# A change to a kernel

A Trainium2 kernel in raw Bass. Each change is traced through the code before it is run; then its result is given, and at the end why.

## The inputs

From the reference program:

~~~python
kernel_name = 'mk_vit_tower_postln_d1_tok_img256_r4_55465c'
~~~

The reference program's inputs, by name, type and shape:

~~~text
x: float32 [4, 1, 1024, 64]
L0_tok_d_gamma_batched: float32 [1024, 1024]
L0_tok_Wq: float32 [64, 64]
L0_tok_bq: float32 [64]
L0_tok_Wk: float32 [64, 64]
L0_tok_bk: float32 [64]
L0_tok_Wv: float32 [64, 64]
L0_tok_bv: float32 [64]
L0_tok_Wo: float32 [64, 64]
L0_tok_bo: float32 [64]
L0_tok_prelu_a: float32 []
L0_attn_W_in: float32 [64, 256]
L0_attn_b_in: float32 [256]
L0_attn_W_conv: float32 [128, 128]
L0_attn_b_conv: float32 [128]
L0_attn_A_log: float32 [128, 16]
L0_attn_W_bc: float32 [128, 32]
L0_attn_b_bc: float32 [32]
L0_attn_W_dt: float32 [128, 128]
L0_attn_b_dt: float32 [128]
L0_attn_W_out: float32 [128, 64]
L0_attn_b_out: float32 [64]
L0_ffn_route_id: int32 [64]
L0_ffn_Wi: float32 [128, 64]
L0_ffn_bi: float32 [128]
L0_ffn_Wr: float32 [2, 16, 128, 128]
L0_ffn_br: float32 [2, 16, 128]
L0_ffn_Ws: float32 [2, 1, 128, 128]
L0_ffn_bs: float32 [2, 1, 128]
L0_ffn_Wo: float32 [64, 128]
L0_ffn_bo: float32 [64]
~~~

## The kernel

This version passes the check below. Parts that the changes do not touch are left out, as marked.

~~~python
from collections import namedtuple
from contextlib import ExitStack
import concourse.bass as bass
from concourse import mybir
F32 = mybir.dt.float32
BF16 = mybir.dt.bfloat16
I32 = mybir.dt.int32
ALU = mybir.AluOpType
ACT = mybir.ActivationFunctionType
AX = mybir.AxisListType
P = 128
IMAGES = 4
T = 1024
D = 64
INNER = 128
STATES = 16
HID = 128
EXPERTS = 16
LAYERS = 2
HALF = T // 2
TILES = T // P
GROUPS = 64
GROUPS_IMG = GROUPS // IMAGES
GROUP = T // GROUPS_IMG
STEPS = STATES
# ... lines 26 to 34 left out
TOTAL = 2 * STATES * IMAGES
# ... lines 36 to 40 left out
FIRST_WORK_USES, WORK_USES = 12, 22
# ... lines 42 to 44 left out
USE_YT, USE_OUT1, USE_VAR1, USE_F0, USE_L1, USE_L2, USE_OUT2, USE_VAR2, USE_ROWS = 0, 2, 3, 4, 6, 8, 10, 11, 12
TAIL_USES = 13
TAIL_SETUP = 3
EARLY, LATE = 0, 1
RESIDUAL, REST, WHOLE = range(3)
TAIL_FILL = {
# ... lines 51 to 54 left out
    (14, LATE): ((USE_OUT2, REST),), (15, LATE): ((USE_VAR2, WHOLE),), (17, EARLY): ((USE_ROWS, WHOLE),),
}
ACT_TAIL = {4: USE_OUT1, 5: USE_VAR1, 6: USE_F0, 7: USE_F0 + 1, 14: USE_OUT2, 15: USE_VAR2, 17: USE_ROWS}
DVE_TAIL = {2: USE_YT, 3: USE_YT + 1, 6: USE_VAR1, 8: USE_L1, 11: USE_L1 + 1, 12: USE_L2, 13: USE_L2 + 1, 16: USE_VAR2}
TAIL_FROM = {
    USE_OUT1: (USE_YT, USE_YT + 1), USE_L1: (USE_F0,), USE_L1 + 1: (USE_F0 + 1,), USE_L2: (USE_L1,),
    USE_L2 + 1: (USE_L1 + 1,), USE_OUT2: (USE_L2, USE_L2 + 1),
}
# ... lines 63 to 71 stand in the diff
BIAS_ROWS = 96
BIAS_STEPS = 6
PACK = [
    ("w_q", D), ("w_k", P), ("wvb", P), ("wo_tok", D), ("w_main_t", 2 * D), ("w_conv", INNER), ("b_main", 1),
    ("b_conv", 1), ("bo_tok", 1), ("prelu_a", 1), ("eps", 1), ("a_log", STATES),
    ("ident", P), ("w_gate", INNER), ("b_gate", 1), ("w_bc", 2 * STATES), ("b_bc", 1),
    ("w_dt", INNER), ("b_dt", 1), ("w_out_t", INNER), ("b_out", 1), ("w_i", HID), ("b_i", 1),
# ... lines 79 to 86 left out
def vit_layer(nc, xT, gammaT, packed, routed_w, route, out):
    with ExitStack() as ctx:
# ... lines 89 to 97 left out
        group_w = sb("group_w", [P, GROUPS_IMG, LAYERS, HID])
# ... lines 99 to 106 left out
        onehot = sb("onehot", [BIAS_ROWS, GROUPS], BF16)
        bias_w = sb("bias_w", [BIAS_ROWS, LAYERS * HID], BF16)
        route_ok = sb("route_ok", [1, 2, GROUPS])
        route_x = sb("route_x", [1, GROUPS], I32)
        w_out_c = sb("w_out_c", [P, D])
        w_o_c = sb("w_o_c", [P, D])
# ... lines 113 to 131 left out
        y_t = sb("y_t", [P, T])
        ln_x = sb("ln_x", [P, HALF])
        ln_q = sb("ln_q", [P, HALF])
        h1T = sb("h1T", [P, HALF])
        ln_y = sb("ln_y", [P, HALF])
        res = sb("res", [P, HALF])
        f = sb("f", [P, T])
        yg = f
# ... lines 140 to 145 left out
        acc_y = ps("acc_y", [P, T])
        slot = ps("decay", [P, T])
        work = ps("work", [P, T])
        acc_r = ps("acc_r", [P, HALF])
        tail = ps("tail", [P, HALF])
        bc_dram = nc.dram_tensor("bc_dram", (IMAGES, 2 * STATES, T), F32, kind="Internal").ap()
        def const(name, rows=P, row0=0):
            at, cols = PACK_AT[name]
            return pack[row0:row0 + rows, at:at + cols]
        ident = const("ident")
# ... lines 156 to 167 left out
        s_rt = sem("route_steps")
# ... lines 169 to 171 left out
        s_gw = [sem(f"group_weights_loaded_{g}") for g in range(2)]
        work_full = sem("work_full")
        work_read = sem("work_read")
        tail_full = sem("tail_full")
        tail_read = sem("tail_read")
# ... lines 177 to 180 left out
        half_y_read = [sem(f"y_of_half_{g}_read") for g in range(2)]
# ... lines 182 to 185 left out
        half_out = [sem(f"normed_of_half_{g}_ready") for g in range(2)]
# ... lines 187 to 196 left out
        s_bias = sem("biases_split")
# ... lines 198 to 209 left out
        scan_done = sem("half_scans_done")
        c_loaded = [sem(f"c_row_loaded_{i}") for i in range(3)]
        hc_ready = sem("halves_of_hc_ready")
        hc_used = sem("halves_of_hc_used")
        y_read = sem("y_read")
        ln_sq = sem("ln_squared")
        ln_log = sem("ln_log_steps")
        ln_out = sem("ln_out")
        rows_ready = sem("rows_ready")
        stored = sem("out_stored")
        PHASES = range(-1, IMAGES + 2)
        def parts(p, n):
            k = STEPS * p + n
            if 0 <= p < IMAGES and p in SPLIT:
                return [(2 * k, 2 * k + 1), (2 * k + 1, 2 * k + 2)]
            return [(2 * k, 2 * k + 2)]
        def last_steps(p, n, i):
# ... lines 227 to 235 stand in the diff
            head = p + 1 if p + 1 < IMAGES else None
            following = p + 2 if p + 2 < IMAGES else None
            return head, following, STEPS * p + n
        def scanned(k):
            return 0 <= k < STEPS * IMAGES
# ... lines 241 to 276 left out
        def gate_at(b):
            if b == 0:
                return slot, slot_full, slot_read, 8
            return work, work_full, work_read, work_use(b, 18)
        def dt_use(b):
            return work_use(b, 10 if b == 0 else 20)
# ... lines 283 to 293 stand in the diff
            _, full, _, before = tail_at(b, use)
            return full, before + 1
        def tail_taken(b, use):
            _, _, read, before = tail_at(b, use)
            return read, before + 1
        block = ctx.enter_context(nc.Block())
        @block.sync
        def _(sp):
            sp.dma_start(x_in[0:D, :], xT[0]).then_inc(s_x, 16)
            sp.dma_start(gam[:, 0, :], gammaT[0:P, :]).then_inc(s_gam[0], 16)
            for j in range(1, TILES):
                sp.dma_start(gam[:, j, :], gammaT[j * P:(j + 1) * P, :]).then_inc(s_gam[j], 16)
            sp.dma_start(expert_w[:, :, 0:EXPERTS, :], routed_w).then_inc(s_rw, 16)
            sp.wait_ge(first_full, 4)
            sp.dma_start(x_in[0:D, :], xT[1]).then_inc(s_x, 16)
            def rows(k, row0):
# ... lines 310 to 312 left out
                first, s = HALF * (n // TILES), 2 * (n % TILES)
# ... lines 314 to 317 left out
            def load_c(k):
                if k >= 3:
                    sp.wait_ge(hc_ready, 2 * (k - 2))
                sp.dma_start(into(c_row, k), rows(k, STATES)).then_inc(c_loaded[k % 3], 16)
            def load_b(k):
                b, n = k // STEPS, k % STEPS
                if n == 0:
                    sp.wait_ge(bc_stored, 64 * (b + 1))
                if k >= 3:
                    for q in begun(2 * (k - 3), 2 * (k - 2)):
                        sp.wait_ge(*ub_made(q))
                sp.dma_start(into(b_row, k), rows(k, 0)).then_inc(b_loaded[k % 3], 16)
# ... lines 330 to 333 left out
            def load_group(b, g):
                if b >= 1:
                    sp.wait_ge(*tail_filled(b - 1, USE_L2 + g // 8))
                sp.dma_start(group_w[:, g, :, :].unsqueeze(2), expert_w[:, :, bass.ds(chosen[g], 1), :])\
                    .then_inc(s_gw[g // 8], 16)
            def load_late_group(g):
# ... lines 340 to 345 stand in the diff
                    if head is not None and n == 11:
                        sp.wait_ge(side_read, side_use(head, SIDE_BC) + 1)
                        for i in range(4):
                            sp.dma_start(bc_dram[head, :, i * 256:(i + 1) * 256], bc[32 * i:32 * i + 32, :])\
# ... lines 350 to 354 left out
                    if n == STEPS - 1 and p + 3 < IMAGES:
                        if head == 0:
                            sp.wait_ge(next_full, 4)
                        else:
                            sp.wait_ge(side_full, side_use(head, SIDE_K1) + 1)
                        sp.dma_start(x_in[0:D, :], xT[p + 3]).then_inc(s_x, 16)
# ... lines 361 to 363 left out
                    if 0 <= p < ALONE and 4 <= n < 12:
                        if p == 0 and n == 4:
                            sp.wait_ge(s_rt, 6)
                            sp.wait_ge(s_cw, 3)
                        for g in (2 * n - 8, 2 * n - 7):
                            look_up_group(p, g)
# ... lines 370 to 383 stand in the diff
                    first = g * HALF + i * HALF // 2
                    sp.dma_start(out[ALONE, first:first + HALF // 2, :].rearrange("(c t) d -> t c d", t=P),
                                 half_res[g].rearrange("p (c i d) -> p i c d", d=D, i=2)[:, i, :, :]).then_inc(stored, 16)
            sp.wait_ge(stored, 32 * ALONE + 64)
        @block.tensor
        def _(pe):
# ... lines 390 to 393 left out
            nc.tensor.matmul(tail[:, 0:D], const("wvb", D), const("wo_tok", D), start=True, stop=True)\
                .then_inc(tail_full, 1)
            def folded_weights():
                pe.wait_ge(tail_read, 1)
                nc.tensor.matmul(tail[:, 192:192 + INNER], const("w_main_t"), const("w_conv"), start=True, stop=True)
                nc.tensor.matmul(tail[:, 320:321], const("w_conv"), const("b_main"), start=True, stop=True)\
                    .then_inc(tail_full, 1)
            def keep_warm(bank, times):
                for _ in range(times):
                    nc.tensor.matmul(bank[:, 0:2 * INNER], gam[:, 0, 0:P], gam[:, 0, 0:2 * INNER], start=True, stop=True)
            def keys(i, bank):
                return nc.tensor.matmul(bank, const("w_k"), x_in[:, i * HALF:(i + 1) * HALF], start=True, stop=True)
            def queries(bank):
                for i in range(2):
                    mm = nc.tensor.matmul(bank[D * i:D * i + D, :], const("w_q"), x_in[:, i * HALF:(i + 1) * HALF],
                                          start=True, stop=True)
                return mm
            def values(bank):
                for c in range(TILES):
                    mm = nc.tensor.matmul(bank[:, c * D:(c + 1) * D], x_in[:, c * P:(c + 1) * P], wvo[:, :],
# ... lines 414 to 434 left out
            def side_projection(b, use):
                pe.wait_ge(side_read, side_use(b, use))
                if use == SIDE_Q:
                    pe.wait_ge(s_x, 16 * (b + 2))
                    mm = queries(acc_r)
                elif use == SIDE_V:
                    mm = values(acc_r)
                else:
                    mm = keys(use == SIDE_K1, acc_r[:, :])
# ... lines 444 to 458 left out
            def retention(b, j):
# ... lines 460 to 465 left out
                for i in range(2):
                    mm = nc.tensor.matmul(acc_r[D * i:D * i + D, :], v_sb[:, j, :],
# ... lines 468 to 486 left out
            def from_xc(b):
                pe.wait_ge(work_read, conv_use(b) + 2)
                for i in range(4):
                    mm = nc.tensor.matmul(acc_r[32 * i:32 * i + 32, 0:256], const("w_bc"),
# ... lines 491 to 497 left out
            def states_out(q):
# ... lines 499 to 503 left out
                if job.state == 0 and job.image:
                    pe.wait_ge(y_read, job.image)
                for c in range(job.halves * TILES // 2):
                    at, to = job.at % 6 * HALF + c * P, job.first + c * P
                    mm = nc.tensor.matmul(acc_y[:, to:to + P], hc[:, at:at + P], ident,
                                          start=(job.state == 0 and c % 4 == 0), stop=(job.state == STATES - 1),
                                          is_transpose=True, skip_group_check=True)
                mm.then_inc(hc_used, job.halves)
            def begin_tail(b, use):
                _, _, read, before = tail_at(b, use)
                pe.wait_ge(read, before)
            def residual(b, use):
                begin_tail(b, use)
                source = hT[:, b % 2, :] if use == USE_OUT1 else h1T[:, :]
                nc.tensor.matmul(tail_at(b, use)[0], const("centre"), source, start=True, stop=False,
# ... lines 519 to 576 stand in the diff
                                     skip_group_check=True)
            def half_layer(g, layer, i, bank, columns):
                if layer == 0:
                    pe.wait_ge(s_lw[g], 16 * 8)
                pe.wait_ge(half_f_ready[g][i], F_IN if layer == 0 else F_L1)
                first = GROUPS_IMG * ALONE + 8 * g + 4 * i
                nc.tensor.matmul(bank[:, columns].rearrange("p (g t) -> p g t", t=GROUP),
# ... lines 584 to 586 left out
                for e in range(4):
                    at = columns.start + e * GROUP
                    mm = nc.tensor.matmul(bank[:, at:at + GROUP], late_w[:, 8 * g + 4 * i + e, layer, :],
                                          half_f[g][:, (4 * i + e) * GROUP:(4 * i + e + 1) * GROUP],
                                          start=False, stop=True, skip_group_check=True)
                mm.then_inc(half_full[g], 1)
            def half_tail(g, part):
                bank_a, bank_b, bank_c = half_banks(g)
# ... lines 595 to 604 stand in the diff
                            at = g * HALF + i * HALF // 2 + c * P
                            mm = nc.tensor.transpose(bank[:, c * P:(c + 1) * P], y_t[:, at:at + P], ident)
                        mm.then_inc(full, 1)
                if part == "out1":
                    for i in range(2):
                        pe.wait_ge(half_f_ready[g][i], F_YG)
                        mm = nc.tensor.matmul(bank_c[D * i:D * i + D, chunk(0)], w_out_c[:, :], half_f[g][:, chunk(i)],
                                              start=False, stop=True, skip_group_check=True)
                    mm.then_inc(full, 1)
                if part == "var1":
                    pe.wait_ge(half_sq[g], 1)
                    nc.tensor.matmul(bank_a[:, chunk(0)], const("average"), half_q[g], start=True, stop=True)\
                        .then_inc(full, 1)
                if part == "f":
                    pe.wait_ge(half_out[g], 1)
                    for i, bank in enumerate((bank_a, bank_b)):
                        nc.tensor.matmul(bank[:, chunk(0)], const("w_i", D, D * i), half_h1[g][D * i:D * i + D, :],
                                         start=True, stop=True).then_inc(full, 1)
                if part == "layer1":
                    half_layer(g, 0, 0, bank_a, chunk(0))
                    half_layer(g, 0, 1, bank_b, chunk(0))
                    nc.tensor.matmul(bank_c[:, chunk(0)], const("centre"), half_h1[g], start=True, stop=False,
                                     skip_group_check=True)
# ... lines 628 to 630 left out
                if part == "out2":
                    for i in range(2):
                        pe.wait_ge(half_f_ready[g][i], F_L2)
                        mm = nc.tensor.matmul(bank_c[D * i:D * i + D, chunk(0)], w_o_c[:, :], half_f[g][:, chunk(i)],
# ... lines 635 to 638 left out
                    nc.tensor.matmul(bank_b[:, chunk(0)], const("average"), half_q[g], start=True, stop=True)\
                        .then_inc(full, 1)
                if part == "rows":
                    pe.wait_ge(half_out[g], 2)
                    for c in range(TILES // 4):
                        mm = nc.tensor.transpose(bank_a[:, c * P:(c + 1) * P], half_y[g][:, c * P:(c + 1) * P], ident)
                    mm.then_inc(full, 1)
            def centred_weights():
                pe.wait_ge(tail_read, 2)
# ... lines 648 to 652 left out
                mm = nc.tensor.matmul(tail[:, 257:258], const("centre"), const("b_o"), start=True, stop=True)
                mm.then_inc(tail_full, 1)
# ... lines 655 to 658 left out
            for p in range(-1, IMAGES):
                for n in range(STEPS):
                    head, following, k = step_of(p, n)
                    for b, m in last_steps(p, n, 0):
                        last_part(b, m, EARLY)
                    if head is not None and n + 1 < TILES:
                        scores(head, n + 1)
# ... lines 666 to 681 stand in the diff
                                half_tail(0, HALF_PE[2 * n + i])
                    if head is not None and n == 9:
                        conv_product(head)
                    if head is not None and n == 10:
# ... lines 686 to 692 left out
                    if p != ALONE:
                        for b, m in last_steps(p, n, 0):
                            last_part(b, m, LATE)
                    if head is not None and n == 9:
                        gate_product(head)
                    if p == -1 and n == 8:
# ... lines 699 to 727 stand in the diff
        def _(act):
            act.dma_start(pack[:, 0:PACK_FIRST], packed[:, 0:PACK_FIRST]).then_inc(s_pack, 16)
            act.dma_start(pack[:, PACK_FIRST:], packed[:, PACK_FIRST:]).then_inc(s_pack2, 16)
            act.preload_act_table_set("natural_log_exp_and_others")
            act.dma_start(route_i[:, :], route.partition_broadcast(BIAS_ROWS)).then_inc(s_route, 16)
            act.wait_ge(s_pack, 16)
            nc.scalar.activation(neg_a[:, :], const("a_log"), ACT.Exp).then_inc(s_ea, 1)
            at = PACK_AT["bo_tok"][0]
            nc.scalar.activation(neg_ba[:, :], pack[:, at:at + 2], ACT.Copy, scale=-1.0).then_inc(s_neg, 1)
# ... lines 737 to 750 left out
            def fill_slot(q):
# ... lines 752 to 757 left out
                for at, halves in ((job.at, 1), (job.at + 1, 1)) if in_halves else ((job.at, job.halves),):
                    if at + halves > 2:
                        act.wait_ge(scan_done, at + halves - 2)
                    first = job.first + (at - job.at) * HALF
# ... lines 762 to 809 left out
            def gates(b):
                pair, full, read, before = gate_at(b)
                if b >= 2:
                    act.wait_ge(*tail_taken(b - 2, USE_YT + 1))
                for i in range(2):
                    at = slice(i * HALF, (i + 1) * HALF)
                    act.wait_ge(full, before + i + 1)
                    nc.scalar.activation(gate[:, b % 2, at], pair[:, at], ACT.Silu, bias=const("b_gate")).then_inc(read, 1)
            def softplus_parts(b):
                if b >= 2:
                    act.wait_ge(decay_ready, 2 * STEPS * (b - 1))
                    act.wait_ge(u_ready, b - 1)
                for i in range(2):
                    act.wait_ge(work_full, dt_use(b) + i + 1)
                    at = slice(i * HALF, (i + 1) * HALF)
                    nc.scalar.activation(delta[:, b % 2, at], work[:, at], ACT.Abs, bias=const("b_dt")).then_inc(sp_step, 1)
                    nc.scalar.activation(work[:, at], work[:, at], ACT.Relu, bias=const("b_dt")).then_inc(sp_step, 1)
            def softplus_curve(b):
                act.wait_ge(sp_step, 6 * b + 4)
# ... lines 829 to 842 stand in the diff
                    if count:
                        act.wait_ge(ln_out, count)
                    bias = b_c[:, 0:1] if use == USE_OUT1 else b_c[:, 1:2]
                    nc.scalar.activation(ln_q[:, :], bank[:, :], ACT.Square, bias=bias).then_inc(ln_sq, 1)
                    nc.scalar.activation(ln_x[:, :], bank[:, :], ACT.Identity, bias=bias)\
                        .then_inc(tail_taken(b, use)[0], 1)
                if use in (USE_VAR1, USE_VAR2):
                    count = 2 * b + (use == USE_VAR2)
                    act.wait_ge(*tail_filled(b, use))
                    nc.scalar.activation(bank[:, :], bank[:, :], ACT.Ln, bias=const("eps")).then_inc(ln_log, 1)
                    act.wait_ge(ln_log, 2 * count + 1)
                    nc.scalar.activation(bank[:, :], bank[:, :], ACT.Exp, scale=-0.5).then_inc(ln_log, 1)
                if use == USE_ROWS:
                    act.wait_ge(*tail_filled(b, use))
                    if b:
                        act.wait_ge(stored, 32 * b)
                    nc.scalar.activation(res[:, :], bank[:, :], ACT.Copy).then_inc(rows_ready, 1)
                    act.wait_ge(rows_ready, b + 1)
                    act.sem_inc(tail_taken(b, use)[0], 1)
                if use in RELUS:
                    i = (use - USE_L1) % 2
                    act.wait_ge(*tail_filled(b, use))
                    nc.scalar.activation(f[:, i * HALF:(i + 1) * HALF], bank[:, :], ACT.Relu)\
                        .then_inc(tail_taken(b, use)[0], 1)
                if use in (USE_F0, USE_F0 + 1):
                    i = use - USE_F0
                    act.wait_ge(*tail_filled(b, use))
                    nc.scalar.activation(f[:, i * HALF:(i + 1) * HALF], bank[:, :], ACT.Relu, bias=const("b_i"))\
                        .then_inc(tail_taken(b, use)[0], 1)
            def half_tail(g, part):
                bank_a, bank_b, bank_c = half_banks(g)
                full = half_full[g]
                if part == "y":
                    act.wait_ge(hc_used, 2 * STEPS * ALONE + STATES * (g + 1))
                    if g == 0:
                        act.wait_ge(*tail_filled(ALONE - 1, USE_YT + 1))
                    for i in range(2):
                        columns = slice(g * HALF + i * HALF // 2, g * HALF + (i + 1) * HALF // 2)
                        nc.scalar.activation(y_t[:, columns], acc_y[:, columns], ACT.Copy).then_inc(half_y_read[g], 1)
                if part in ("square1", "square2"):
                    second = part == "square2"
                    act.wait_ge(full, FULL_OUT2 if second else FULL_OUT1)
                    nc.scalar.activation(half_q[g], bank_c[:, chunk(0)], ACT.Square, bias=b_c[:, second:second + 1])\
                        .then_inc(half_sq[g], 1)
                    if second:
                        act.wait_ge(half_out[g], 1)
                    nc.scalar.activation(half_x[g], bank_c[:, chunk(0)], ACT.Identity, bias=b_c[:, second:second + 1])\
                        .then_inc(half_x_ready[g], 1)
                if part in ("log1", "log2"):
                    second = part == "log2"
                    bank = bank_b if second else bank_a
                    act.wait_ge(full, FULL_VAR2 if second else FULL_VAR1)
                    nc.scalar.activation(bank[:, chunk(0)], bank[:, chunk(0)], ACT.Ln, bias=const("eps"))\
                        .then_inc(half_log[g], 1)
                    act.wait_ge(half_log[g], 3 if second else 1)
                    nc.scalar.activation(bank[:, chunk(0)], bank[:, chunk(0)], ACT.Exp, scale=-0.5)\
                        .then_inc(half_log[g], 1)
                if part == "f":
                    for i, bank in enumerate((bank_a, bank_b)):
                        if g == 0 or i == 0:
                            act.wait_ge(full, FULL_F + i)
                            nc.scalar.activation(half_f[g][:, chunk(i)], bank[:, chunk(0)], ACT.Relu, bias=const("b_i"))\
                                .then_inc(half_f_ready[g][i], 1)
                if part in ("layer1", "layer2"):
                    second = part == "layer2"
                    for i, bank in enumerate((bank_a, bank_b)):
                        if g == 0 or i == 1:
                            act.wait_ge(full, (FULL_L2 if second else FULL_L1) + i)
                            nc.scalar.activation(half_f[g][:, chunk(i)], bank[:, chunk(second)], ACT.Relu)\
                                .then_inc(half_f_ready[g][i], 1)
                if part == "rows":
                    act.wait_ge(full, FULL_ROWS)
                    nc.scalar.activation(half_res[g], bank_a[:, chunk(0)], ACT.Copy).then_inc(half_rows[g], 1)
            first_evictions()
            for p in PHASES:
                for n in range(STEPS):
# ... lines 919 to 921 left out
                    for i, (start, end) in enumerate(parts(p, n)):
# ... lines 923 to 938 left out
                        if i == 0 and following is not None and head > 0 and n in SIDE_AT:
                            side_eviction(head, SIDE_AT[n])
                        for q in ended(start, end):
                            if JOBS[q].halves == 1 and JOBS[q].first == 0:
# ... lines 943 to 958 stand in the diff
                half_tail(1, "layer2")
                half_tail(1, "square2")
                half_tail(1, "log2")
                half_tail(1, "rows")
            end_of_program()
        @block.gpsimd
        def _(pool):
            def combine_weights():
# ... lines 967 to 973 left out
                for layer in range(LAYERS):
                    w = expert_w[:, layer, 0:EXPERTS, :]
                    nc.gpsimd.tensor_tensor(w, w, expert_w[:, layer, EXPERTS, :].unsqueeze(1)
                                            .broadcast_to([P, EXPERTS, HID]), ALU.add).then_inc(s_cw, 1)
# ... lines 978 to 1008 left out
        def _(dve):
# ... lines 1010 to 1116 left out
            def weight_scores(b, j):
# ... lines 1118 to 1124 left out
                if TILES * b + j >= 2:
                    dve.wait_ge(gv_done, TILES * b + j - 1)
# ... lines 1127 to 1134 left out
            def step_sizes(b):
                dve.wait_ge(sp_step, 6 * b + 6)
                for i in range(2):
                    at = slice(i * HALF, (i + 1) * HALF)
                    nc.vector.tensor_tensor(delta[:, b % 2, at], work[:, at], delta[:, b % 2, at], ALU.add)\
                        .then_inc(delta_ready, 1)
                dve.wait_ge(delta_ready, 2 * b + 2)
                dve.sem_inc(work_read, 2)
            def inputs(b):
# ... lines 1144 to 1151 stand in the diff
                    _, _, read, before = gate_at(b)
# ... lines 1153 to 1159 stand in the diff
                        .then_inc(tail_taken(b, use)[0], 1)
                if use in (USE_VAR1, USE_VAR2):
                    count = 2 * b + (use == USE_VAR2)
                    dve.wait_ge(ln_log, 2 * count + 2)
                    if use == USE_VAR1 and b:
                        dve.wait_ge(*tail_filled(b - 1, USE_OUT2))
                    if use == USE_VAR2 and b:
                        dve.wait_ge(*tail_filled(b - 1, USE_ROWS))
                    nc.vector.tensor_tensor(h1T[:, :] if use == USE_VAR1 else ln_y[:, :], ln_x[:, :], bank[:, :],
                                            ALU.mult).then_inc(ln_out, 1)
                    dve.wait_ge(ln_out, count + 1)
                    dve.sem_inc(tail_taken(b, use)[0], 1)
            def half_tail(g, part):
                bank_a, bank_b, bank_c = half_banks(g)
                full = half_full[g]
                if part == "y":
                    for i, bank in enumerate((bank_a, bank_b)):
                        dve.wait_ge(full, FULL_Y + i)
                        at = g * HALF + i * HALF // 2
                        nc.vector.tensor_tensor(half_f[g][:, chunk(i)], gate[:, ALONE % 2, at:at + HALF // 2],
                                                bank[:, chunk(0)], ALU.mult).then_inc(half_f_ready[g][i], 1)
                if part in ("var1", "var2"):
                    second = part == "var2"
                    bank = bank_b if second else bank_a
                    dve.wait_ge(half_log[g], 4 if second else 2)
                    dve.wait_ge(half_x_ready[g], 1 + second)
                    nc.vector.tensor_tensor((half_y if second else half_h1)[g], half_x[g], bank[:, chunk(0)], ALU.mult)\
                        .then_inc(half_out[g], 1)
                if part == "f":
                    dve.wait_ge(full, FULL_F + 1)
                    nc.vector.tensor_scalar(half_f[g][:, chunk(1)], bank_b[:, chunk(0)], const("b_i"), 0.0, ALU.add, ALU.max)\
                        .then_inc(half_f_ready[g][1], 1)
                if part in ("layer1", "layer2"):
                    second = part == "layer2"
                    dve.wait_ge(full, FULL_L2 if second else FULL_L1)
                    nc.vector.tensor_scalar(half_f[g][:, chunk(0)], bank_a[:, chunk(second)], 0.0, None, ALU.max)\
                        .then_inc(half_f_ready[g][0], 1)
            for p in PHASES:
                for n in range(STEPS):
# ... lines 1199 to 1205 left out
                    for i, (start, end) in enumerate(parts(p, n)):
                        for q in ended(start, end):
                            if q:
                                scan_job(q)
# ... lines 1210 to 1215 stand in the diff
                        prelu(head)
                    if head == 0 and n == 11:
                        next_evictions((0, 1, 2))
                    if head is not None and n == 12:
                        step_sizes(head)
                    if head is not None and n == 13:
# ... lines 1222 to 1224 left out
                    if p != ALONE:
                        for b, m in last_steps(p, n, 0):
                            last_part(b, m)
                    if p == -1 and n == 8:
                        routes()
                        centred_weights()
                        split_biases()
# ... lines 1232 to 1237 stand in the diff
                half_tail(1, "layer2")
                half_tail(1, "var2")
            end_of_program()
def kernel(**inputs):
# ... lines 1242 to 1286 left out
    for layer in range(LAYERS):
# ... lines 1288 to 1309 left out
~~~

## The check

Each version is built for the chip and then run in the instruction-level simulator with its race detector on. The run must end, and the outputs must be finite and agree with the reference within bounds. A version can fail by a data race, a semaphore race, a deadlock, NaN or inf, wrong values, a read of memory that it has not written, or a refusal by the build. The simulator fills memory that was never written with NaN and refuses most reads of bytes that still belong to an earlier tile. The race detector takes semaphore waits and drains, with what follows from them, as order. Queue order serves between TensorE's matmuls and transposes, except in the row-tile case below; on another engine it does not order a compute instruction's write after an earlier compute instruction's read, whatever the distance. It also counts as data races, when nothing orders them, two engines on one PSUM bank and 32-partition quadrant, reads included; two matmuls from different row tiles of one tiling mode into one bank and quadrant; and two Pool instructions in which different Q7 cores both read or both write the same 16 partitions, the cores being counted from each operand's start partition. A wait on an engine's compute instruction covers its earlier compute instructions. Most reads of SBUF or PSUM bytes last written under another tensor's name are refused, padding included.

## Change 1, to the kernel above

~~~diff
--- before.py
+++ after.py
@@ -63,9 +63,23 @@
 ALONE = IMAGES - 1
 LAST_STEPS = 19
 RELUS = (USE_L1, USE_L1 + 1, USE_L2, USE_L2 + 1)
-HALF_PE = {20: "y", 21: "out1", 22: "var1", 24: "f", 25: "layer1", 27: "layer2", 28: "out2", 29: "var2", 31: "rows"}
-HALF_ACT = {20: "y", 22: "square1", 23: "log1", 24: "f", 26: "layer1", 28: "layer2", 29: "square2", 30: "log2", 31: "rows"}
-HALF_DVE = {21: "y", 23: "var1", 30: "var2"}
+BESIDE = ALONE - 1
+BESIDE_TAIL = (USE_YT, USE_OUT1, USE_F0, USE_L1, USE_L2, USE_OUT2, USE_VAR2, USE_ROWS)
+BESIDE_WORK = (USE_YT + 1, USE_VAR1, USE_F0 + 1, USE_L1 + 1, USE_L2 + 1)
+BESIDE_PE = {
+    5: (USE_YT, USE_YT + 1), 7: (USE_OUT1,), 9: (USE_VAR1,), 12: (USE_F0, USE_F0 + 1), 14: (USE_L1,), 15: (USE_L1 + 1,),
+    16: (USE_L2,), 17: (USE_L2 + 1,), 19: (USE_OUT2,), 21: (USE_VAR2,), 24: (USE_ROWS,),
+}
+BESIDE_Y = 3
+BESIDE_ACT = {
+    7: (USE_OUT1,), 9: (USE_VAR1,), 12: (USE_F0, USE_F0 + 1), 14: (USE_L1,), 15: (USE_L1 + 1,), 16: (USE_L2,),
+    17: (USE_L2 + 1,), 19: (USE_OUT2,), 21: (USE_VAR2,), 24: (USE_ROWS,),
+}
+BESIDE_DVE = {5: (USE_YT,), 6: (USE_YT + 1,), 11: (USE_VAR1,), 23: (USE_VAR2,)}
+BESIDE_STORE = 13
+HALF_PE = {21: "y", 22: "out1", 24: "var1", 27: "f", 29: "layer1", 31: "layer2"}
+HALF_ACT = {19: "y", 22: "square1", 24: "log1", 27: "f", 29: "layer1", 31: "layer2"}
+HALF_DVE = {21: "y", 26: "var1"}
 FULL_Y, FULL_OUT1, FULL_VAR1, FULL_F, FULL_L1, FULL_L2, FULL_OUT2, FULL_VAR2, FULL_ROWS = 1, 3, 4, 5, 7, 9, 11, 12, 13
 F_YG, F_IN, F_L1, F_L2 = 1, 2, 3, 4
 WARM_FROM, WARM_TO = 2, 20
@@ -227,9 +241,7 @@
             steps = []
             if i == 0 and 0 <= p - 2 < ALONE - 1 and n + STEPS < LAST_STEPS:
                 steps.append((p - 2, n + STEPS))
-            if p == ALONE:
-                steps += [(p - 1, m) for m in range(LAST_STEPS) if 2 + 8 * m // 5 == 2 * n + i]
-            elif i == 0 and 0 <= p - 1 < ALONE:
+            if i == 0 and 0 <= p - 1 < BESIDE:
                 steps.append((p - 1, n))
             return steps
         def step_of(p, n):
@@ -283,11 +295,16 @@
         def side_use(b, use):
             return use if b == 0 else 1 + SIDE_USES * (b - 1) + use
         def tail_at(b, use):
+            if b == BESIDE and use in BESIDE_WORK:
+                return (work[:, 0:HALF], work_full, work_read,
+                        FIRST_WORK_USES + WORK_USES * ALONE + BESIDE_WORK.index(use))
+            if b == BESIDE:
+                return tail[:, :], tail_full, tail_read, TAIL_SETUP + TAIL_USES * b + BESIDE_TAIL.index(use)
             return tail[:, :], tail_full, tail_read, TAIL_SETUP + TAIL_USES * b + use
         def half_banks(g):
             if g == 0:
                 return work[:, 0:HALF], work[:, HALF:T], acc_r[:, :]
-            return slot[:, HALF:T], tail[:, :], work[:, HALF:T]
+            return slot[:, HALF:T], tail[:, :], slot[:, 0:HALF]
         def chunk(i):
             return slice(i * HALF // 2, (i + 1) * HALF // 2)
         def tail_filled(b, use):
@@ -340,6 +357,11 @@
                 sp.wait_ge(work_read, work_use(ALONE, 2 * TILES))
                 sp.dma_start(late_w[:, g, :, :].unsqueeze(2), expert_w[:, :, bass.ds(chosen[g], 1), :])\
                     .then_inc(s_lw[g // 8], 16)
+            def store_rows(b):
+                sp.wait_ge(rows_ready, b + 1)
+                for g in range(2):
+                    sp.dma_start(out[b, g * HALF:(g + 1) * HALF, :].rearrange("(c t) d -> t c d", t=P),
+                                 res[:, :].rearrange("p (c i d) -> p i c d", d=D, i=2)[:, g, :, :]).then_inc(stored, 16)
             for p in PHASES:
                 for n in range(STEPS):
                     head, following, k = step_of(p, n)
@@ -370,14 +392,11 @@
                     if 0 <= p < ALONE and n >= 12:
                         for g in range(4 * n - 48, 4 * n - 44):
                             load_group(p, g)
-                    for i in range(len(parts(p, n))):
-                        for b, m in last_steps(p, n, i):
-                            if m == LAST_STEPS - 1:
-                                sp.wait_ge(rows_ready, b + 1)
-                                for g in range(2):
-                                    sp.dma_start(out[b, g * HALF:(g + 1) * HALF, :].rearrange("(c t) d -> t c d", t=P),
-                                                 res[:, :].rearrange("p (c i d) -> p i c d", d=D, i=2)[:, g, :, :])\
-                                        .then_inc(stored, 16)
+                    for b, m in last_steps(p, n, 0):
+                        if m == LAST_STEPS - 1:
+                            store_rows(b)
+                    if p == ALONE and n == BESIDE_STORE:
+                        store_rows(BESIDE)
             for g in range(2):
                 sp.wait_ge(half_rows[g], 1)
                 for i in range(2):
@@ -519,58 +538,62 @@
                                  skip_group_check=True)
             def last_part(b, n, half_step):
                 for use, part in TAIL_FILL.get((n, half_step), ()):
-                    bank = tail_at(b, use)[0]
                     if part == RESIDUAL:
                         residual(b, use)
-                        continue
-                    if part == WHOLE:
-                        begin_tail(b, use)
-                    if use in (USE_YT, USE_YT + 1):
-                        i = use - USE_YT
-                        pe.wait_ge(y_read, b + 1)
-                        for c in range(4 * i, 4 * i + 4):
-                            mm = nc.tensor.transpose(bank[:, (c % 4) * P:(c % 4 + 1) * P], y_t[:, c * P:(c + 1) * P],
-                                                     ident)
-                    elif use in (USE_OUT1, USE_OUT2):
-                        weights, source = (w_out_c, yg) if use == USE_OUT1 else (w_o_c, f)
-                        for i in range(2):
-                            mm = nc.tensor.matmul(bank[D * i:D * i + D, :], weights[:, :],
-                                                  source[:, i * HALF:(i + 1) * HALF],
-                                                  start=False, stop=True, skip_group_check=True)
-                    elif use in (USE_VAR1, USE_VAR2):
-                        pe.wait_ge(ln_sq, 2 * b + (1 if use == USE_VAR1 else 2))
-                        mm = nc.tensor.matmul(bank[:, :], const("average"), ln_q[:, :], start=True, stop=True)
-                    elif use in (USE_F0, USE_F0 + 1):
-                        i = use - USE_F0
-                        pe.wait_ge(ln_out, 2 * b + 1)
-                        mm = nc.tensor.matmul(bank[:, :], const("w_i", D, D * i), h1T[D * i:D * i + D, :],
-                                              start=True, stop=True)
-                    elif use in (USE_L1, USE_L1 + 1, USE_L2, USE_L2 + 1):
-                        layer, i = (use - USE_L1) // 2, (use - USE_L1) % 2
-                        if b == 0 and use == USE_L1:
-                            pe.wait_ge(s_bias, BIAS_STEPS)
-                            pe.wait_ge(s_rt, 3)
-                        if layer == 0:
-                            pe.wait_ge(s_gw[i], 16 * 8 * (b + 1))
-                        first = GROUPS_IMG * b + 8 * i
-                        nc.tensor.matmul(bank[:, :].rearrange("p (g t) -> p g t", t=GROUP),
-                                         bias_w[:, layer * HID:(layer + 1) * HID],
-                                         onehot[:, first:first + 8].unsqueeze(2).broadcast_to([BIAS_ROWS, 8, GROUP]),
-                                         start=True, stop=False, skip_group_check=True)
-                        for g in range(8 * i, 8 * i + 8):
-                            mm = nc.tensor.matmul(bank[:, (g % 8) * GROUP:(g % 8 + 1) * GROUP], group_w[:, g, layer, :],
-                                                  f[:, g * GROUP:(g + 1) * GROUP], start=False, stop=True,
-                                                  skip_group_check=True)
-                    elif use == USE_ROWS:
-                        pe.wait_ge(ln_out, 2 * b + 2)
-                        for c in range(TILES // 2):
-                            mm = nc.tensor.transpose(bank[:, c * P:(c + 1) * P], ln_y[:, c * P:(c + 1) * P], ident)
-                    mm.then_inc(tail_filled(b, use)[0], 1)
+                    else:
+                        fill_tail(b, use, part)
+            def fill_tail(b, use, part):
+                bank = tail_at(b, use)[0]
+                if part == WHOLE and use in (USE_OUT1, USE_OUT2):
+                    residual(b, use)
+                elif part == WHOLE:
+                    begin_tail(b, use)
+                if use in (USE_YT, USE_YT + 1):
+                    i = use - USE_YT
+                    pe.wait_ge(y_read, b + 1)
+                    for c in range(4 * i, 4 * i + 4):
+                        mm = nc.tensor.transpose(bank[:, (c % 4) * P:(c % 4 + 1) * P], y_t[:, c * P:(c + 1) * P],
+                                                 ident)
+                elif use in (USE_OUT1, USE_OUT2):
+                    weights, source = (w_out_c, yg) if use == USE_OUT1 else (w_o_c, f)
+                    for i in range(2):
+                        mm = nc.tensor.matmul(bank[D * i:D * i + D, :], weights[:, :],
+                                              source[:, i * HALF:(i + 1) * HALF],
+                                              start=False, stop=True, skip_group_check=True)
+                elif use in (USE_VAR1, USE_VAR2):
+                    pe.wait_ge(ln_sq, 2 * b + (1 if use == USE_VAR1 else 2))
+                    mm = nc.tensor.matmul(bank[:, :], const("average"), ln_q[:, :], start=True, stop=True)
+                elif use in (USE_F0, USE_F0 + 1):
+                    i = use - USE_F0
+                    pe.wait_ge(ln_out, 2 * b + 1)
+                    mm = nc.tensor.matmul(bank[:, :], const("w_i", D, D * i), h1T[D * i:D * i + D, :],
+                                          start=True, stop=True)
+                elif use in (USE_L1, USE_L1 + 1, USE_L2, USE_L2 + 1):
+                    layer, i = (use - USE_L1) // 2, (use - USE_L1) % 2
+                    if b == 0 and use == USE_L1:
+                        pe.wait_ge(s_bias, BIAS_STEPS)
+                        pe.wait_ge(s_rt, 3)
+                    if layer == 0:
+                        pe.wait_ge(s_gw[i], 16 * 8 * (b + 1))
+                    first = GROUPS_IMG * b + 8 * i
+                    nc.tensor.matmul(bank[:, :].rearrange("p (g t) -> p g t", t=GROUP),
+                                     bias_w[:, layer * HID:(layer + 1) * HID],
+                                     onehot[:, first:first + 8].unsqueeze(2).broadcast_to([BIAS_ROWS, 8, GROUP]),
+                                     start=True, stop=False, skip_group_check=True)
+                    for g in range(8 * i, 8 * i + 8):
+                        mm = nc.tensor.matmul(bank[:, (g % 8) * GROUP:(g % 8 + 1) * GROUP], group_w[:, g, layer, :],
+                                              f[:, g * GROUP:(g + 1) * GROUP], start=False, stop=True,
+                                              skip_group_check=True)
+                elif use == USE_ROWS:
+                    pe.wait_ge(ln_out, 2 * b + 2)
+                    for c in range(TILES // 2):
+                        mm = nc.tensor.transpose(bank[:, c * P:(c + 1) * P], ln_y[:, c * P:(c + 1) * P], ident)
+                mm.then_inc(tail_filled(b, use)[0], 1)
             def half_residual(g, bank):
                 if g == 0:
                     pe.wait_ge(side_read, side_use(ALONE, SIDE_BC) + 1)
                 else:
-                    pe.wait_ge(half_out[0], 2)
+                    pe.wait_ge(scan_done, TOTAL - 1)
                 for i in range(2):
                     nc.tensor.matmul(bank[D * i:D * i + D, chunk(0)], const("centre", D, D * g)[:, D * g:D * g + D],
                                      hT[D * g:D * g + D, ALONE % 2, chunk(i)], start=True, stop=False,
@@ -595,10 +618,10 @@
                 full = half_full[g]
                 if part == "y":
                     if g == 0:
-                        pe.wait_ge(work_read, FIRST_WORK_USES + WORK_USES * ALONE)
+                        pe.wait_ge(*tail_taken(BESIDE, BESIDE_WORK[-1]))
                     else:
                         pe.wait_ge(scan_done, TOTAL)
-                        pe.wait_ge(tail_read, TAIL_SETUP + TAIL_USES * ALONE)
+                        pe.wait_ge(*tail_taken(BESIDE, BESIDE_TAIL[-1]))
                     for i, bank in enumerate((bank_a, bank_b)):
                         pe.wait_ge(half_y_read[g], 1 + i)
                         for c in range(TILES // 4):
@@ -666,16 +689,17 @@
                     if head is not None and n < TILES:
                         retention(head, n)
                     for i, (start, end) in enumerate(parts(p, n)):
-                        if i:
-                            for b, m in last_steps(p, n, i):
-                                last_part(b, m, EARLY)
                         if p == ALONE and WARM_FROM <= 2 * n + i < WARM_TO:
                             keep_warm(work[:, HALF:T], 1)
+                        if p == ALONE and 2 * n + i >= 22:
+                            if 2 * n + i == 22:
+                                pe.wait_ge(half_y_read[0], 2)
+                            keep_warm(acc_y, 1)
                         for q in ended(start - 4, end - 4):
                             states_out(q)
                         if p == ALONE:
-                            for b, m in last_steps(p, n, i):
-                                last_part(b, m, LATE)
+                            for use in BESIDE_PE.get(2 * n + i, ()):
+                                fill_tail(BESIDE, use, WHOLE)
                             if 2 * n + i in HALF_PE:
                                 if HALF_PE[2 * n + i] == "y":
                                     half_residual(0, half_banks(0)[2])
@@ -699,29 +723,29 @@
                         centred_weights()
                         keep_warm(slot, 2)
             def end_of_program():
-                half_residual(1, half_banks(1)[2])
                 for q in ended(TOTAL - 4, TOTAL - 2):
                     states_out(q)
-                pe.wait_ge(scan_done, TOTAL)
-                keep_warm(slot, 1)
+                half_residual(1, half_banks(1)[2])
+                keep_warm(acc_y, 1)
                 for q in ended(TOTAL - 2, TOTAL):
                     states_out(q)
-                keep_warm(slot, 1)
+                half_tail(0, "out2")
                 half_tail(1, "y")
-                keep_warm(slot, 1)
+                half_tail(0, "var2")
                 half_tail(1, "out1")
-                keep_warm(slot, 1)
+                keep_warm(acc_y, 1)
+                half_tail(0, "rows")
                 half_tail(1, "var1")
-                keep_warm(slot, 3)
+                keep_warm(acc_y, 3)
                 half_tail(1, "f")
-                keep_warm(slot, 1)
+                keep_warm(acc_y, 1)
                 half_tail(1, "layer1")
                 half_tail(1, "layer2")
-                keep_warm(slot, 1)
+                keep_warm(acc_y, 1)
                 half_tail(1, "out2")
-                keep_warm(slot, 1)
+                keep_warm(acc_y, 1)
                 half_tail(1, "var2")
-                keep_warm(slot, 3)
+                keep_warm(acc_y, 3)
                 half_tail(1, "rows")
             end_of_program()
         @block.scalar
@@ -829,14 +853,16 @@
                 nc.scalar.activation(delta[:, b % 2, :], delta[:, b % 2, :], ACT.Exp, scale=-1.0).then_inc(sp_step, 1)
                 act.wait_ge(sp_step, 6 * b + 5)
                 nc.scalar.activation(delta[:, b % 2, :], delta[:, b % 2, :], ACT.Ln, bias=1.0).then_inc(sp_step, 1)
+            def y_out(b):
+                act.wait_ge(hc_used, 2 * STEPS * (b + 1))
+                nc.scalar.activation(y_t[:, :], acc_y[:, :], ACT.Copy).then_inc(y_read, 1)
             def last_part(b, n):
                 if n == 1:
-                    act.wait_ge(hc_used, 2 * STEPS * (b + 1))
-                    nc.scalar.activation(y_t[:, :], acc_y[:, :], ACT.Copy).then_inc(y_read, 1)
-                use = ACT_TAIL.get(n)
-                if b == ALONE - 1 and DVE_TAIL.get(n) in RELUS:
-                    use = DVE_TAIL[n]
-                bank = None if use is None else tail_at(b, use)[0]
+                    y_out(b)
+                if n in ACT_TAIL:
+                    take_tail(b, ACT_TAIL[n])
+            def take_tail(b, use):
+                bank = tail_at(b, use)[0]
                 if use in (USE_OUT1, USE_OUT2):
                     count = 2 * b + (use == USE_OUT2)
                     act.wait_ge(*tail_filled(b, use))
@@ -943,16 +969,24 @@
                                 save_carry(q)
                         for b, m in last_steps(p, n, i):
                             last_part(b, m)
-                        if p == ALONE and 2 * n + i in HALF_ACT:
-                            half_tail(0, HALF_ACT[2 * n + i])
                         for q in range(len(JOBS)):
                             if own_limit(start) <= JOBS[q].at < own_limit(end) and on_vector(q):
                                 own_decay(q)
+                        if p == ALONE:
+                            if 2 * n + i == BESIDE_Y:
+                                y_out(BESIDE)
+                            for use in BESIDE_ACT.get(2 * n + i, ()):
+                                take_tail(BESIDE, use)
+                            if 2 * n + i in HALF_ACT:
+                                half_tail(0, HALF_ACT[2 * n + i])
                     if head is not None and n == 8:
                         act.preload_act_table_set("silu_and_others")
             def end_of_program():
                 half_tail(1, "y")
+                half_tail(0, "square2")
+                half_tail(0, "log2")
                 half_tail(1, "square1")
+                half_tail(0, "rows")
                 half_tail(1, "log1")
                 half_tail(1, "f")
                 half_tail(1, "layer1")
@@ -1144,8 +1178,10 @@
                 dve.wait_ge(delta_ready, 2 * b + 2)
                 nc.vector.tensor_tensor(u[:, b % 2, :], delta[:, b % 2, :], xc, ALU.mult).then_inc(u_ready, 1)
             def last_part(b, n):
-                use = DVE_TAIL.get(n)
-                bank = None if use is None else tail_at(b, use)[0]
+                if n in DVE_TAIL:
+                    take_tail(b, DVE_TAIL[n])
+            def take_tail(b, use):
+                bank = tail_at(b, use)[0]
                 if use in (USE_YT, USE_YT + 1):
                     at = slice((use - USE_YT) * HALF, (use - USE_YT + 1) * HALF)
                     dve.wait_ge(*tail_filled(b, use))
@@ -1153,7 +1189,7 @@
                     dve.wait_ge(read, before + 2)
                     nc.vector.tensor_tensor(yg[:, at], gate[:, b % 2, at], bank[:, :], ALU.mult)\
                         .then_inc(tail_taken(b, use)[0], 1)
-                if use in RELUS and b < ALONE - 1:
+                if use in RELUS:
                     i = (use - USE_L1) % 2
                     dve.wait_ge(*tail_filled(b, use))
                     nc.vector.tensor_scalar(f[:, i * HALF:(i + 1) * HALF], bank[:, :], 0.0, None, ALU.max)\
@@ -1210,6 +1246,8 @@
                         if p == ALONE:
                             for b, m in last_steps(p, n, i):
                                 last_part(b, m)
+                            for use in BESIDE_DVE.get(2 * n + i, ()):
+                                take_tail(BESIDE, use)
                             if 2 * n + i in HALF_DVE:
                                 half_tail(0, HALF_DVE[2 * n + i])
                     if head is not None and n == 8:
@@ -1232,6 +1270,7 @@
             def end_of_program():
                 weigh_last()
                 half_tail(1, "y")
+                half_tail(0, "var2")
                 half_tail(1, "var1")
                 half_tail(1, "f")
                 half_tail(1, "layer1")
~~~

### Trace

1. The hunks, in order.
- Constants: BESIDE = 2. BESIDE_TAIL has 8 uses and BESIDE_WORK has 5. New slot tables for PE, ACT and DVE, with shifted HALF_* tables.
- last_steps: image 2 no longer gets steps in phase 3.
- tail_at: for image 2, five uses move to work[:, 0:HALF] with work_full/work_read, and eight stay on tail. half_banks(1)[2] becomes slot[:, 0:HALF].
- SP: store_rows, with image 2 stored at n = 13.
- PE: last_part is split into fill_tail. half_residual(1) waits on scan_done 127. The waits of half_tail "y" change, warm matmuls go to acc_y, and the end order changes.
- ACT: y_out, take_tail, the slot tables and the end order.
- DVE: take_tail, RELUS for every image that uses last_part, BESIDE_DVE and the end order.

2. Semaphore bases. TAIL_SETUP + 13*2 = 29, so image 2 has tail uses 29 (YT), 30 (OUT1), 31 (F0), 32 (L1), 33 (L2), 34 (OUT2), 35 (VAR2) and 36 (ROWS). The work base is 12 + 22*3 = 78: YT+1 78, VAR1 79, F0+1 80, L1+1 81, L2+1 82. The old half_tail(0, "y") wait was work_read 78, so the base agrees with it. The new one is tail_taken(2, L2+1), that is 83. The counts are consistent.

3. Does image 1 lose a late part? For p = 3 last_steps gives (1, 16), (1, 17), (1, 18) at n = 0, 1, 2. PE runs EARLY at the top of each n, and LATE now runs only for p != ALONE. The last printed fills are (15, LATE) VAR2 in phase 2 and (17, EARLY) ROWS at n = 1. ROWS is the final use, so nothing is dropped.

4. y_out(2) on ACT at slot 3 waits on hc_used 96. PE slot 3 handles jobs ended in the window 95 to 96, which supplies 96. State 0 of image 3 goes out at PE slot 4 and waits on y_read 3, raised by y_out. There is no cycle there.

5. Warm matmuls on acc_y write columns 0:256, in bank 0. From slot 22 they follow half_y_read[0] >= 2, both ACT reads of columns 0:512. The second half of image 3 goes to columns 512 and up, in the other bank. ACT "y" at slot 19 waits on hc_used 112, which PE slot 19 reaches. This closes.

6. `half_banks(1)[2]` = `slot[:, 0:HALF]`: the last half put there is 126 (even). scan_done 127 covers scans 0 to 126, so the residual matmul follows the last reader. Bank slot[:, HALF:T] waits on scan_done 128 in "y", which closes that bank as well.

7. Now fill_tail(2, USE_OUT1, WHOLE) at PE slot 7. It calls residual, whose begin_tail is `_, _, read, before = tail_at(b, use)` and `pe.wait_ge(read, before)`. This gives tail_read >= 30. The 30th increment is DVE's YT multiply, which writes yg[:, 0:HALF].
The next matmuls read `source[:, i * HALF:(i + 1) * HALF]` for i = 0 and 1, with source yg (= f).

8. Who orders i = 1? f[:, 512:1024] is written by DVE in take_tail(2, USE_YT + 1) at DVE slot 6, with `.then_inc(tail_taken(b, use)[0], 1)`. For this use that semaphore is work_read, reaching 79. OUT1 waits on tail_read only. In the old numbering OUT1 had before = 3 + 13b + 2, which counted both YT uses on one semaphore; the move of YT+1 to work takes that away.
TAIL_FROM names (USE_YT, USE_YT + 1) for OUT1, but neither begin_tail, residual nor fill_tail reads it, and their bodies are printed whole.

9. Could another PE wait cover it? Between PE slots 5 and 7 stand keep_warm, which has no wait, and states_out for jobs ending near 98 to 100. DVE's YT+1 comes after the scan of slot 6, which ends half 102. Waits for halves up to 99 concern scans three to five slots earlier. The waits inside states_out are left out, but a requirement for hc of half 99 has no need to reach DVE's later multiply. begin_tail of VAR1, which does wait on work_read 79, is at PE slot 9, after OUT1. On the printed lines nothing orders the write of f[:, 512:1024] before the matmul read.

10. The same test on the other uses.
- F0 and F0+1 wait on ln_out 5.
- L1 reads f[:, 0:512] after tail_read 32 (F0 taken).
- L1+1 reads f[:, 512:1024] after work_read 81 (F0+1 taken).
- L2 waits on tail_read 33 (L1 taken), and L2+1 on work_read 82 (L1+1 taken). These close.
- OUT2 waits on tail_read 34, which is L2 taken. It reads both halves of f, while the second half is written by ACT at L2+1, which raises work_read to 83. That wait comes only at half_tail(0, "y"), slot 21; OUT2 is at slot 19. This is a second gap of the same kind.

11. Remaining places.
- ROWS on ACT waits on stored 64. SP stores image 1 at n = 2 and image 2 at n = 13 after rows_ready 3, raised at ACT slot 24. No cycle is visible.
- y_t is rewritten by half_tail(0, "y") after tail_filled(2, YT+1), and that wait covers the earlier YT transposes.
- The keep_warm on work[:, HALF:T] ends at slot 19, and image 2 uses the other bank of work.
- half_tail(0, "rows") uses work[:, 0:HALF] after its own chain, waiting on half_out 2.

12. Weighing. Banks and counts are consistent, and no deadlock shows. The firm fault is that PE's OUT1 projection of image 2 reads yg[:, 512:1024] without waiting for DVE's YT+1 product; OUT2 repeats it against ACT's relu. Actual timing may often leave the values right, since DVE is a slot ahead, but a detector that takes only semaphore waits and drains as order between engines should report the pair. The forecast is a data race on f, met at OUT1 first.

Verdict before the run: it fails with a data race (chance of passing: 5 in 100).

### Result

The version failed with a data race.

~~~text
RaceCondition: Single-core race (core 0)
WRITE(f) without proper synchronization with prior op READ(f) which is PE instruction #763, but this WRITE is only synchronized with PE instructions through #750.
Prior Instruction I-2433 :  PE Matmult out=[dt.float32@tail_set+32768:[[512, 64], [1, 512]]] in=[dt.float32@f_set+512:[[1024, 128], [1, 512]], dt.float32@w_out_c_set:[[64, 128], [1, 64]]] start_tensor_calc=False stop_tensor_calc=True tile_size=(128, 64) tile_position=(0, 64)  update:S[tail_full]++1
Current Instruction I-4610 : DVE TensorTensor wait:S[work_read]>=54 out=[dt.float32@f_set+512:[[1024, 128], [1, 512]]] in=[dt.float32@gate_set+512:[[2048, 128], [1, 512]], dt.float32@work_set:[[1024, 128], [1, 512]]] op=AluOpType.mult  update:S[work_read]++1
~~~

## Trying a fix

Step 8 found this fault. `dve` I-4610 is image 2's USE_YT + 1 product: its `work_read` >= 54 is only the gate wait. PE #763 is the OUT1 matmul for i = 1, reading `f` unordered. OUT1 needs `work_read` 79; step 10's OUT2 needs 83.

~~~diff
--- before.py
+++ after.py
@@ -557,4 +557,6 @@
                 elif use in (USE_OUT1, USE_OUT2):
                     weights, source = (w_out_c, yg) if use == USE_OUT1 else (w_o_c, f)
+                    for made in TAIL_FROM[use]:
+                        pe.wait_ge(*tail_taken(b, made))
                     for i in range(2):
                         mm = nc.tensor.matmul(bank[D * i:D * i + D, :], weights[:, :],
~~~

Both projections now wait for each half of `f`: `tail_read` 30 and `work_read` 79 for OUT1, 34 and 83 for OUT2. For images 0 and 1 the waits repeat counts already reached. DVE's product stands at slot 6 and ACT's relu at slot 17, before PE's slots 7 and 19, so no cycle is visible. The remaining risk is a hidden fault in SP's store at n = 13 or in aliased half buffers on left-out lines. Chance of passing: 85 in 100.

The patched version passed the check.

The pass confirms that both `TAIL_FROM` waits serve without a deadlock; the patched version was not run on a chip. The patch cures the fault. For image 2 the matmul of i = 0 now also waits for the second half of `f`, which it does not read. For images 0 and 1 it repeats counts that `begin_tail` has awaited. The OUT2 wait mends the gap of step 10, which no run tested alone and which was judged without the left-out waits of `states_out`. No other printed place shows the slip.

## Why change 1 failed

The rule, from the Trainium skill's architecture page, is that engines run in parallel and synchronize only through semaphores. A wait on one semaphore says nothing of a compute producer that counts on another, unless it covers that producer as earlier compute of the same engine or through another wait or drain. In the starting kernel both YT uses counted on `tail_read`, as did both L2 uses, so the single `before` of OUT1 or OUT2 covered both halves of `f`. A chip could read stale data too (not run).

The trace in hindsight. Steps 7 to 9 decided it: the same read, the same missing count, and OUT1 met first.

Step 12 is false in "DVE is a slot ahead". DVE's product follows the scan of half 102, while PE at slot 7 handles only the half 99 job before OUT1. The message also has the read before the write, so PE was ahead.

Step 9 left the waits inside `states_out` open, as those lines are left out. The report settles that none covers the pair. Step 6 takes the buffer of half 126 from left-out lines.

Step 10's second gap, OUT2 against the L2+1 relu, was never reported, since the failing run stopped at OUT1. The patched version lacks it, because `TAIL_FROM` gives OUT2 both L2 uses. The pass also bears out step 11: SP's store at n = 13 closes no cycle.

To carry over. When some uses of one ordered counter move to another counter, recheck each consumer whose single wait used to cover several producers. Here the second half of `f`, whose use had moved to `work_read`, was left without a wait that covered it.
